# A change to a kernel

A Trainium2 kernel in Tile. Each change is traced through the code before it is run; then its result is given, and at the end why.

## The inputs

From the reference program:

~~~python
kernel_name = 'mk_seq_postln_d1_jaxref_r8_310f0e'
~~~

The reference program's inputs, by name, type and shape:

~~~text
L0_attn_x: float32 [16, 512, 128]
L0_attn_Wq: float32 [128, 128]
L0_attn_Wk: float32 [128, 128]
L0_attn_Wv: float32 [128, 128]
L0_attn_Wo: float32 [128, 128]
L0_attn_G1: float32 [128, 8]
L0_attn_G2: float32 [8, 128]
L0_attn_gamma: float32 [128]
L0_attn_beta: float32 [128]
L0_attn_theta: float32 [16, 1, 8]
L0_ffn_router_w: float32 [8, 128]
L0_ffn_rg: float32 [8, 128, 512]
L0_ffn_ru: float32 [8, 128, 512]
L0_ffn_rd: float32 [8, 512, 128]
L0_ffn_sg: float32 [128, 1024]
L0_ffn_su: float32 [128, 1024]
L0_ffn_sd: float32 [1024, 128]
~~~

## The kernel

This version passes the check below. Parts that the changes do not touch are left out, as marked.

~~~python
import math
from contextlib import ExitStack
import concourse.bass as bass
import concourse.tile as tile
from concourse import mybir
from concourse.bass import ds, ts
from concourse.masks import make_identity
from concourse._compat import with_exitstack
F32 = mybir.dt.float32
I32 = mybir.dt.int32
AF = mybir.ActivationFunctionType
ALU = mybir.AluOpType
AX = mybir.AxisListType
PSUM = bass.MemoryType.PSUM
DRAM = bass.MemoryType.DRAM
ORDERED = {mybir.EngineType.PE, mybir.EngineType.Activation, mybir.EngineType.DVE, mybir.EngineType.Pool}
P = 128
B, N, D = 16, 512, 128
NC = N // P
T = B * N
NT = T // P
E, CAP, IR, IS = 8, 1280, 512, 1024
NS = CAP // P
NSLOT = E * CAP
# ... lines 25 to 29 left out
C1 = 102944.0 / 2 ** 14
C2 = 2.0 * math.pi - C1
MAGIC = 1.5 * 2.0 ** 23
PI_BELOW = 3.141592
HALF = P // 2
# ... lines 35 to 55 left out
):
    nc = tc.nc
    outv = out.rearrange("(t p) d -> p t d", p=P)
    keep = ctx.enter_context(tc.tile_pool(name="keep", bufs=1))
    dram = ctx.enter_context(tc.tile_pool(name="dram", bufs=1, space=DRAM))
    small = ctx.enter_context(tc.tile_pool(name="small", bufs=4))
    hp = ctx.enter_context(tc.tile_pool(name="hid", bufs=3))
# ... lines 63 to 65 left out
    ident = keep.tile([P, P], F32, name="ident")
# ... lines 67 to 73 left out
    base = x1T.rearrange("p (t d) -> p t d", d=D)
# ... lines 75 to 77 left out
    count = keep.tile([P, E], F32, name="count")
# ... lines 79 to 82 left out
    def ln_stats(src, mv, n):
        st = small.tile([P, n, 6], F32, tag="st", name="st")
# ... lines 85 to 96 left out
        nc.scalar.activation(root, var, AF.Sqrt, bias=eps_col)
# ... lines 98 to 100 left out
    def shared_steps(b):
# ... lines 102 to 104 left out
        half = IS // P // 2
        def gate_half(i):
            if i % half == 0:
                h[i // half] = hp.tile([P, half, N], F32, tag="h", name=f"h_{b}_{i}")
# ... lines 109 to 118 left out
        def up_half(i):
            pool, tag = home["u"]
            pu = pool.tile([P, N], F32, tag=tag, name=f"pu_{b}_{i}")
            nc.tensor.matmul(pu, su_sb[:, ts(i, P)], seq, start=True, stop=True)
            nc.vector.tensor_tensor(h[i // half][:, i % half, :], h.pop(("s", i)), pu, ALU.mult)
            latest[0] = h[i // half][:, i % half, 0:1]
        def down_half(c, k):
            if k == 0:
                pool, tag = home["d"]
                h["d"] = pool.tile([P, D], F32, tag=tag, name=f"pd_{b}_{c}")
            pd = h["d"]
            for i in range(k * half, k * half + half):
                nc.tensor.matmul(
                    pd, h[k][:, i - k * half, ts(c, P)], sd_sb[:, i, :], start=(i == 0), stop=(i == IS // P - 1)
                )
            if k == 1:
                t = b * NC + c
                nc.vector.tensor_tensor(base[:, t, :], pd, x1[:, t, 0:D], ALU.add)
                done.add(t)
# ... lines 138 to 147 left out
    latest = [None]
    UP_NS, DOWN_NS = 860, 890
    def shared_order(seqs):
        steps, behind = [], []
        for b in seqs:
            up, down = shared_steps(b)
            steps += up[:4] + behind + up[4:]
            behind = down
        return steps + behind
    feed = shared_order(range(B))
    groups = [(0, 6), (6, 12), (12, 16)]
    with ExitStack() as ph:
        cst = ph.enter_context(tc.tile_pool(name="cst", bufs=1))
        wk1 = ph.enter_context(tc.tile_pool(name="wk1", bufs=1))
# ... lines 162 to 171 stand in the diff
            xts[b] = xT = wk2.tile([P, NC, P + HALF], F32, tag="xT", name=f"xT_{b}")
            nc.sync.dma_start(xT, xt[b])
        def load_x(b):
            xs[b] = x_sb = xp.tile([P, NC, D], F32, tag="x_sb", name=f"x_{b}")
            nc.sync.dma_start(x_sb, x[b].rearrange("(c p) d -> p c d", p=P))
        ordered = ExitStack()
        ordered.enter_context(tc.manual_schedule(engines=ORDERED))
        if True:
            th_row = cst.tile([1, D + HALF], F32, name="th_row")
            nc.scalar.dma_start(th_row, theta.unsqueeze(0))
            W = cst.tile([P, 512], F32, name="W")
            nc.scalar.dma_start(W, wqkv)
            g1t_sb = cst.tile([8, D], F32, name="g1t_sb")
            nc.sync.dma_start(g1t_sb, g1t)
            g2_sb = cst.tile([8, D], F32, name="g2_sb")
            nc.sync.dma_start(g2_sb, g2)
            xts[0] = wk2.tile([P, NC, P + HALF], F32, tag="xT", name="xT_0")
            nc.sync.dma_start(xts[0][:, 0:1], xt[0, :, 0:1])
            nc.sync.dma_start(xts[0][:, 1:], xt[0, :, 1:])
            ones = cst.tile([P, P], F32, name="ones")
            nc.vector.memset(ones, 1.0)
            zcol = cst.tile([P, 1], F32, name="zcol")
            nc.vector.memset(zcol, 0.0)
            half_pi = cst.tile([P, 1], F32, name="half_pi")
            nc.vector.memset(half_pi, math.pi / 2)
            by_turn = cst.tile([1, P], F32, name="by_turn")
            nc.vector.memset(by_turn, 1.0 / (2.0 * math.pi))
            warm = cst.tile([P, 1], F32, name="warm")
            nc.scalar.activation(warm, half_pi, AF.Silu)
            load_x(0)
            wo_sb = cst.tile([P, D], F32, name="wo_sb")
            rw_sb = cst.tile([P, 32], F32, name="rw_sb")
            nc.vector.memset(rw_sb, 0.0)
            gam = cst.tile([P, D], F32, name="gam")
            bet = cst.tile([P, D], F32, name="bet")
            load_xT(1)
            nc.sync.dma_start(wo_sb, wo)
            nc.sync.dma_start(rw_sb[:, 0:E], router_t)
            nc.sync.dma_start(gam, gamma.partition_broadcast(P))
            nc.sync.dma_start(bet, beta.partition_broadcast(P))
            load_x(1)
            posi = cst.tile([P, NC], I32, name="posi")
            nc.gpsimd.iota(posi, pattern=[[P, NC]], base=0, channel_multiplier=1)
            pos = cst.tile([P, 2, NC], F32, name="pos")
            nc.vector.tensor_copy(pos[:, 0, :], posi)
            posj = cst.tile([P, NC], I32, name="posj")
            for at, of in ((0, HALF), (HALF, 0)):
                nc.gpsimd.iota(posj[at : at + HALF, :], pattern=[[P, NC]], base=of, channel_multiplier=1)
# ... lines 220 to 229 stand in the diff
            pth = ps_w.tile([P, M], F32, tag="w", name="pth")
            nc.tensor.matmul(pth, ones[0:1, :], th_row, start=True, stop=True)
            ptu = ps_w.tile([P, M], F32, tag="w", name="ptu")
            nc.tensor.matmul(ptu, by_turn, th_row, start=True, stop=True)
            pg = ps_w.tile([P, D], F32, tag="w", name="pg12")
            nc.tensor.matmul(pg, g1t_sb, g2_sb, start=True, stop=True)
            cst_tok = cst.tile([P, NC, 2, 16, 2, 8], F32, name="cst_tok")
            scratch = hp.tile([P, 10, M], F32, tag="h", name="scratch")
            turns_of = wk1.tile([P, M], F32, tag="o", name="turns_of")
            th_sb = wk1.tile([P, M], F32, tag="w", name="th_sb")
            both = (slice(0, D), 0), (slice(D, M), 1)
            def linear(c, th):
                for m, order in both:
# ... lines 243 to 285 stand in the diff
            bmask = cst.tile([P, 64], F32, name="bmask")
            nc.gpsimd.memset(bmask, 1.0)
            same_head = bmask.rearrange("p (a i u d) -> p a i u d", i=2, u=2, d=8)
            nc.gpsimd.affine_select(
                same_head, same_head, pattern=[[-64, 2], [-16, 2], [-32, 2], [0, 8]], compare_op=ALU.is_ge, fill=0.0,
                base=0, channel_multiplier=1,
            )
            nc.gpsimd.affine_select(
                same_head, same_head, pattern=[[64, 2], [16, 2], [32, 2], [0, 8]], compare_op=ALU.is_ge, fill=0.0,
                base=15, channel_multiplier=-1,
            )
            for at in (0, HALF):
                rows = causal[at : at + HALF, :]
# ... lines 299 to 305 stand in the diff
            startrow = cst.tile([P, E], F32, name="startrow")
            goes_on = {}
            for n in sorted({(b1 - b0) * NC for b0, b1 in groups}):
                goes_on[n] = cst.tile([P, E, n + 1], F32, name=f"goes_on{n}")
            tri = cst.tile([P, P], F32, name="tri")
            toki = cst.tile([P, NT], I32, name="toki")
# ... lines 312 to 321 stand in the diff
            nc.gpsimd.affine_select(
# ... lines 323 to 475 stand in the diff
            po = ps_w.tile([P, NC, D], F32, tag="w", name=f"po_{b}")
            for c in range(NC):
                nc.tensor.matmul(po[:, c, :], oT[:, ts(c, P)], wo_sb, start=True, stop=True)
            nc.gpsimd.tensor_tensor(x_sb, x_sb, bet.unsqueeze(1).to_broadcast([P, NC, D]), ALU.add)
            yield
            o = wk1.tile([P, NC, D], F32, tag="o", name=f"o_{b}")
            nc.vector.scalar_tensor_tensor(o, gate, 1.0, po, ALU.add, ALU.mult)
            yield
            mv = small.tile([P, NC, 2], F32, tag="mv", name="mv")
            ln_stats(o, mv, NC)
            r = rstd_of(mv[:, :, 1], NC, LN_EPS)
            yield
            w = wk1.tile([P, NC, D], F32, tag="w", name=f"w_{b}")
            nb1 = small.tile([P, NC], F32, tag="nb1", name="nb1")
            nc.vector.scalar_tensor_tensor(nb1, mv[:, :, 0], -1.0, r, ALU.mult, ALU.mult)
            for c in range(NC):
                nc.scalar.activation(
                    w[:, c, :], o[:, c, :], AF.Identity, bias=nb1[:, c : c + 1], scale=r[:, c : c + 1]
# ... lines 494 to 497 left out
            nc.vector.tensor_tensor(w, w, gam.unsqueeze(1).to_broadcast([P, NC, D]), ALU.mult)
            nc.vector.tensor_tensor(w, w, x_sb, ALU.add)
# ... lines 500 to 506 left out
            nc.vector.scalar_tensor_tensor(nb, mv2[:, :, 0], -1.0, r2, ALU.mult, ALU.mult)
            def normed_rows(*chunks):
                for c in chunks:
                    nc.scalar.activation(
                        x1[:, b * NC + c, 0:D], w[:, c, :], AF.Identity, bias=nb[:, c : c + 1], scale=r2[:, c : c + 1]
                    )
            normed_rows(0, 1)
            sq = small.tile([P, NC], F32, tag="sq", name="sq")
            nc.vector.tensor_tensor(sq, r2, r2, ALU.mult)
            nc.vector.tensor_tensor(sq, sq, mv2[:, :, 1], ALU.mult)
            nc.vector.tensor_scalar(sq, sq, RMS_EPS, None, ALU.add)
            nc.gpsimd.tensor_tensor(rms[:, mine], sq, neghalf[:, :NC], ALU.pow)
            yield
            normed_rows(2, 3)
            yield
            px1 = ps_w.tile([P, N], F32, tag="w", name=f"px1_{b}")
# ... lines 523 to 528 stand in the diff
                nc.tensor.matmul(
                    plg[32 * c : 32 * c + 32, :], rw_sb, x1T[:, ds(b * N + c * P, P)], start=True, stop=True
                )
            lg = wk1.tile([P, P], F32, tag="lg", name=f"lg_{b}")
            nc.scalar.copy(lg, plg)
            yield
            yield
            plt = ps_w.tile([P, NC, 32], F32, tag="w", name=f"plt_{b}")
            nc.tensor.transpose(plt.rearrange("p c e -> p (c e)"), lg, ident)
            nc.vector.tensor_copy(logits[:, mine, :], plt[:, :, 0:E])
            normed.add(b)
        def route(b0, b1):
            t0, n = b0 * NC, (b1 - b0) * NC
            mine = slice(t0, t0 + n)
            def wide(name):
                return rp.tile([P, n, E], F32, tag=name, name=f"{name}_{b0}")
            def narrow(name):
                return rp.tile([P, n], F32, tag=name, name=f"{name}_{b0}")
            def by_token(t):
                return t.unsqueeze(2).to_broadcast([P, n, E])
            def by_expert(t):
                return t.unsqueeze(1).to_broadcast([P, n, E])
            prob = wide("prob")
            nc.vector.tensor_tensor(prob, logits[:, mine, :], by_token(rms[:, mine]), ALU.mult)
            yield
            top = narrow("top")
# ... lines 555 to 557 left out
            yield "exp"
            nc.scalar.activation(prob, prob, AF.Exp)
            yield "wait"
            tot = narrow("tot")
            nc.vector.tensor_reduce(tot, prob, AX.X, ALU.add)
# ... lines 563 to 565 left out
            nc.vector.tensor_tensor(prob, prob, by_token(tot), ALU.mult)
            yield
            nc.vector.scalar_tensor_tensor(prob, prob, FLT_MIN, prob, ALU.is_ge, ALU.mult)
            yield
            tops = rp.tile([P, 2, n], F32, tag="tops", name=f"tops_{b0}")
            hots = rp.tile([P, 2, n, E], F32, tag="hots", name=f"hots_{b0}")
# ... lines 572 to 590 left out
            both = narrow("both")
# ... lines 592 to 599 left out
            yield "wait"
# ... lines 601 to 604 left out
            tots = rp.tile([P, E, n + 1], F32, tag="tots", name=f"tots_{b0}")
            nc.scalar.copy(tots[:, :, 1:], pin[:, 1].rearrange("p t e -> p e t"))
            inside = rp.tile([P, n, E], F32, tag="sel", name=f"inside_{b0}")
            nc.scalar.copy(inside, pin[:, 0])
            nc.vector.tensor_copy(tots[:, :, 0], count)
            yield
            sums = rp.tile([P, E, n + 1], F32, tag="sums", name=f"sums_{b0}")
            nc.vector.tensor_tensor_scan(
                sums.rearrange("p e t -> p (e t)"), goes_on[n].rearrange("p e t -> p (e t)"),
                tots.rearrange("p e t -> p (e t)"), 0.0, ALU.mult, ALU.add,
            )
            yield
            rank = rp.tile([P, n, E], F32, tag="prob", name=f"rank_{b0}")
            nc.vector.tensor_tensor(rank, sums[:, :, :n].rearrange("p e t -> p t e"), inside, ALU.add)
            nc.vector.tensor_copy(count, sums[:, :, n])
            yield
            nc.vector.tensor_tensor(tmp, rank, by_expert(startrow), ALU.add)
            yield
            nc.vector.scalar_tensor_tensor(tmp, rank, float(CAP), tmp, ALU.is_lt, ALU.mult)
            yield
            nc.vector.tensor_tensor(hots, hots, tmp.unsqueeze(1).to_broadcast([P, 2, n, E]), ALU.mult)
            yield
            slot = rp.tile([P, 2, n], F32, tag="slot", name=f"slot_{b0}")
            nc.vector.tensor_reduce(slot, hots, AX.X, ALU.add)
            yield
            nc.vector.tensor_scalar(idx[:, :, mine], slot, float(NSLOT), None, ALU.add)
            scatters.extend((k, t) for t in range(t0, t0 + n) for k in range(2))
        def scatter(k, t):
            i = nc.gpsimd.indirect_dma_start(
                out=xg_dram[:, :],
                out_offset=bass.IndirectOffsetOnAxis(ap=idx[:, k, t : t + 1], axis=0),
                in_=x1[:, t, :],
                in_offset=None,
                bounds_check=NSLOT - 1,
                oob_is_err=False,
            )
            tc.declare_no_dep(i.ins, group="scatter", reason="rows of different slots")
            tc.add_to_no_dep_group("scatter", i.ins)
        beat = cst.tile([P, 1], F32, name="beat")
        def scatter_behind(column=None):
            if scatters:
                if column is not None:
# ... lines 647 to 652 stand in the diff
        def advance(gens, slot=None):
            for g in list(gens):
                if told.get(id(g)) == slot:
                    told[id(g)] = next(g, gens)
# ... lines 657 to 671 stand in the diff
                g = todo[0][1]
                if told.get(id(g)) not in (None, slot):
                    return
                r = told[id(g)] = next(g, todo)
                if r is todo:
                    todo.pop(0)
                    del told[id(g)]
                if r is not None:
                    return
        def stopped(*what):
            if todo and told.get(id(todo[0][1])) in what:
                told[id(todo[0][1])] = None
# ... lines 684 to 779 stand in the diff
                    fill(fills.pop(0))
                t += 1
        ordered.close()
    with ExitStack() as ph:
        wp = ph.enter_context(tc.tile_pool(name="wexp", bufs=2))
        ep = ph.enter_context(tc.tile_pool(name="eio", bufs=2))
        esp = ph.enter_context(tc.tile_pool(name="esil", bufs=3))
        yp = ph.enter_context(tc.tile_pool(name="yrow", bufs=6))
        gp = ph.enter_context(tc.tile_pool(name="gath", bufs=3))
        fp = ph.enter_context(tc.tile_pool(name="fin", bufs=3))
        ps_g = ph.enter_context(tc.tile_pool(name="ps_g", bufs=3, space=PSUM))
        ps_d = ph.enter_context(tc.tile_pool(name="ps_d", bufs=2, space=PSUM))
# ... lines 792 to 794 left out
        def load_expert(e):
# ... lines 796 to 801 left out
            xg = wp.tile([P, NS, R], F32, tag="xg", name=f"xg_{e}")
            nc.sync.dma_start(xg, xg_dram[ts(e, CAP), :].rearrange("(c p) d -> p c d", p=P))
            got[e] = rg_sb, ru_sb, rd_sb, xg
        xgTs, targets, taken = {}, {}, {}
        def clear_rows(e, o0, n):
            if o0 == 0:
                taken[e] = ok = ep.tile([P, 2, NS], I32, tag="ok", name=f"ok_{e}")
                nc.vector.tensor_scalar(ok[:, 0], slotno, count[:, e : e + 1], -1.0, ALU.is_lt, ALU.mult)
                nc.vector.tensor_scalar(ok[:, 1], slotno, count[:, e : e + 1], float(NOBODY), ALU.is_ge, ALU.mult)
            here = slice(o0 // P, (o0 + n) // P)
            rows = got[e][3][:, here, :].bitcast(I32)
            nc.vector.tensor_tensor(
                rows, rows, taken[e][:, 0, here].unsqueeze(2).to_broadcast([P, n // P, R]), ALU.bitwise_and
            )
        def turn_rows(e, o0, n):
            if o0 == 0:
                xgTs[e] = ep.tile([P, CAP], F32, tag="xgT", name=f"xgT_{e}")
            xg = got[e][3]
            pt = ps_d.tile([P, N], F32, tag="d", name=f"ept_{e}_{o0}")
# ... lines 821 to 823 left out
        def targets_of(e):
            xg = got[e][3]
            mine = float(E - e)
            second = ep.tile([P, NS], F32, tag="second", name=f"second_{e}")
            nc.vector.tensor_scalar(second, xg[:, :, D + 1], mine, None, ALU.not_equal)
            to = ep.tile([P, NS], I32, tag="to", name=f"to_{e}")
# ... lines 830 to 836 left out
        def back(e, h, o0, c):
            to, wt = targets[e]
            at = o0 // P + c
# ... lines 840 to 861 left out
        def add_up(b):
            for k in range(2):
                t0 = b * NC
                m = sum(t in done for t in range(t0, t0 + NC))
                for to, c0, c1 in ((base[:, :, :], 0, m), (x1[:, :, 0:D], m, NC)):
                    if c0 < c1:
                        rows = to[:, t0 + c0 : t0 + c1, :]
# ... lines 869 to 875 left out
        def finish_lot(lot):
# ... lines 877 to 885 left out
            at = begun
# ... lines 887 to 890 left out
            at = begun
# ... lines 892 to 903 left out
        with tc.manual_schedule(engines=ORDERED):
# ... lines 905 to 919 left out
            for e in range(E):
                rg_sb, ru_sb, rd_sb, _ = got[e]
# ... lines 922 to 952 left out
            while feed or ends:
                if feed:
                    _, _, f = feed.pop(0)
# ... lines 956 to 976 left out
def kernel(**inputs):
# ... lines 978 to 987 left out
    first = _np.concatenate([a["Wq"].reshape(D, 16, 8), no_gate, kv[:, :, 0].reshape(D, 16, 8)], axis=2)
# ... lines 989 to 1017 left out
~~~

## The check

Each version is built for the chip and then run in the instruction-level simulator with its race detector on. The run must end, and the outputs must be finite and agree with the reference within bounds. A version can fail by a data race, a semaphore race, a deadlock, NaN or inf, wrong values, a read of memory that it has not written, or a refusal by the build. The simulator fills memory that was never written with NaN and refuses most reads of bytes that still belong to an earlier tile. Tile gives a tile its slot at its first write; tiles of one tag take their slots in the order in which the code first writes them, while other ready work may be reordered; a deadlock over slots is found when the kernel is built.

## Change 1, to the kernel above

~~~diff
--- before.py
+++ after.py
@@ -162,10 +162,10 @@
         wk2 = ph.enter_context(tc.tile_pool(name="wk2", bufs=2))
         wk3 = ph.enter_context(tc.tile_pool(name="wk3", bufs=3))
         xp = ph.enter_context(tc.tile_pool(name="xp", bufs=4))
-        etp = ph.enter_context(tc.tile_pool(name="etp", bufs=8))
+        etp = ph.enter_context(tc.tile_pool(name="etp", bufs=4))
         rp = ph.enter_context(tc.tile_pool(name="route", bufs=1))
-        ps_e = ph.enter_context(tc.tile_pool(name="ps_e", bufs=4, space=PSUM))
-        ps_w = ph.enter_context(tc.tile_pool(name="ps_w", bufs=4, space=PSUM))
+        ps_q = ph.enter_context(tc.tile_pool(name="ps_q", bufs=1, space=PSUM))
+        ps_w = ph.enter_context(tc.tile_pool(name="ps_w", bufs=6, space=PSUM))
         home.update(g=(ps_w, "w"), u=(ps_w, "w"), d=(ps_w, "w"))
         xs, xts = {}, {}
         def load_xT(b):
@@ -220,10 +220,8 @@
             nc.vector.tensor_copy(pos[:, 1, :], posj)
             rowi = cst.tile([P, 1], I32, name="rowi")
             nc.gpsimd.iota(rowi, pattern=[[0, 1]], base=0, channel_multiplier=1)
-            NVP = 4
-            vpads = [cst.tile([P, 8, 2, 40], F32, name=f"vpad{i}") for i in range(NVP)]
-            for vp in vpads[:2]:
-                nc.gpsimd.memset(vp, 0.0)
+            vpads = [cst.tile([P, 2, 8, 2, 40], F32, name=f"vpad{i}") for i in range(2)]
+            nc.gpsimd.memset(vpads[0], 0.0)
             def nought(tile_, n):
                 nc.scalar.copy(tile_, zcol.to_broadcast([P, n]))
             M = D + HALF
@@ -243,43 +241,57 @@
                     nc.scalar.activation(
                         scratch[:, NC + c, m], th[:, m], AF.Copy, scale=pos[:, order, c : c + 1]
                     )
-            linear(0, pth)
-            linear(1, pth)
+            for c in range(2):
+                linear(c, pth)
             nc.scalar.copy(
                 W[:, 0:384].rearrange("p (h n) -> p h n", n=24)[:, :, 8:16], pg.rearrange("p (h d) -> p h d", d=8)
             )
             nc.scalar.copy(th_sb, pth)
-        def angles(c, turns):
-            a, k = scratch[:, c], scratch[:, 8 + c % 2]
-            for m, order in both:
-                nc.vector.tensor_scalar(a[:, m], turns[:, m], pos[:, order, c : c + 1], MAGIC, ALU.mult, ALU.add)
+            for c in range(2, NC):
+                linear(c, th_sb)
+        def angles(q, turns):
+            two = slice(2 * q, 2 * q + 2)
+            a, k = scratch[:, two], scratch[:, 8:10]
+            for c in range(2):
+                for m, order in both:
+                    nc.vector.tensor_scalar(
+                        a[:, c, m], turns[:, m], pos[:, order, 2 * q + c : 2 * q + c + 1], MAGIC, ALU.mult, ALU.add
+                    )
+            yield
             nc.vector.tensor_scalar(k, a, MAGIC, None, ALU.subtract)
-            nc.vector.scalar_tensor_tensor(a, k, -C1, scratch[:, NC + c], ALU.mult, ALU.add)
+            yield
+            nc.vector.scalar_tensor_tensor(
+                a, k, -C1, scratch[:, NC + 2 * q : NC + 2 * q + 2], ALU.mult, ALU.add
+            )
+            yield
             nc.vector.scalar_tensor_tensor(a, k, -C2, a, ALU.mult, ALU.add)
             nc.vector.tensor_scalar(k, a, -PI_BELOW, PI_BELOW, ALU.max, ALU.min)
+            yield
         def by_twos(heads):
             return heads.rearrange("p (a u i) s d -> p a u i s d", u=2, i=2)
-        def sines(c):
-            nc.scalar.activation(scratch[:, NC + c], scratch[:, c], AF.Abs)
-            for s, (from_, scale, bias) in enumerate(
-                [(scratch[:, NC + c], -1.0, half_pi), (scratch[:, 8 + c % 2], 1.0, 0.0)]
-            ):
+        def sines(q):
+            two = slice(2 * q, 2 * q + 2)
+            sizes = scratch[:, NC + 2 * q : NC + 2 * q + 2]
+            nc.scalar.activation(sizes, scratch[:, two], AF.Abs)
+            for s, (from_, scale, bias) in enumerate([(sizes, -1.0, half_pi), (scratch[:, 8:10], 1.0, 0.0)]):
                 nc.scalar.activation(
-                    cst_tok[:, c, 0, :, s, :], from_[:, 0:D].rearrange("p (h d) -> p h d", d=8), AF.Sin,
+                    cst_tok[:, two, 0, :, s, :], from_[:, :, 0:D].rearrange("p c (h d) -> p c h d", d=8), AF.Sin,
                     scale=scale, bias=bias,
                 )
-                nc.scalar.activation(
-                    by_twos(cst_tok[:, c, 1])[:, :, 1, :, s, :],
-                    from_[:, D:].rearrange("p (a i d) -> p a i d", i=2, d=8), AF.Sin, scale=scale, bias=bias,
-                )
-        def same(c):
-            to, of = (by_twos(cst_tok[:, c, a])[:, :, 0].rearrange("p a i s d -> p a (i s d)") for a in (1, 0))
-            nc.vector.tensor_copy(to, of)
+                for c in range(2):
+                    nc.scalar.activation(
+                        by_twos(cst_tok[:, 2 * q + c, 1])[:, :, 1, :, s, :],
+                        from_[:, c, D:].rearrange("p (a i d) -> p a i d", i=2, d=8), AF.Sin, scale=scale, bias=bias,
+                    )
+        def same(q):
+            for c in range(2 * q, 2 * q + 2):
+                to, of = (by_twos(cst_tok[:, c, a])[:, :, 0].rearrange("p a i s d -> p a (i s d)") for a in (1, 0))
+                nc.vector.tensor_copy(to, of)
         if True:
             causal = cst.tile([P, HALF], F32, name="causal")
-            angles(0, ptu)
+            for _ in angles(0, ptu):
+                pass
             nc.vector.tensor_copy(turns_of, ptu)
-            angles(1, turns_of)
             par = cst.tile([P, 2], F32, name="par")
             nc.gpsimd.tensor_tensor(causal[:, 0:1], scratch[:, 8, 0:1], zcol, ALU.mult)
             nc.gpsimd.memset(causal, 1.0)
@@ -299,7 +311,7 @@
                 nc.gpsimd.affine_select(
                     rows, rows, pattern=[[1, HALF]], compare_op=ALU.is_ge, fill=0.0, base=0, channel_multiplier=-1
                 )
-            nc.gpsimd.memset(vpads[2], 0.0)
+            nc.gpsimd.memset(vpads[1], 0.0)
             expi = cst.tile([P, E], I32, name="expi")
             expf = cst.tile([P, E], F32, name="expf")
             first = cst.tile([P, E], F32, name="first")
@@ -312,10 +324,6 @@
             sloti = cst.tile([P, NS], I32, name="sloti")
         def constants_of_routing():
             nc.gpsimd.iota(expi, pattern=[[1, E]], base=0, channel_multiplier=0)
-            nc.vector.tensor_copy(expf, expi)
-            nc.vector.tensor_scalar(first, expf, -1.0, float(E), ALU.mult, ALU.add)
-            nc.vector.tensor_scalar(startrow, expf, float(CAP), float(-NSLOT), ALU.mult, ALU.add)
-            nc.vector.memset(count, 0.0)
             for g in goes_on.values():
                 nc.gpsimd.memset(g, 1.0)
                 nc.gpsimd.memset(g[:, :, 0], 0.0)
@@ -323,153 +331,173 @@
                 tri, ones, pattern=[[1, P]], compare_op=ALU.is_gt, fill=0.0, base=0, channel_multiplier=-1
             )
             nc.gpsimd.iota(toki, pattern=[[P, NT]], base=0, channel_multiplier=1)
+            nc.gpsimd.iota(sloti, pattern=[[P, NS]], base=0, channel_multiplier=1)
+        def constants_as_numbers():
+            nc.vector.tensor_copy(expf, expi)
+            nc.vector.tensor_scalar(first, expf, -1.0, float(E), ALU.mult, ALU.add)
+            nc.vector.tensor_scalar(startrow, expf, float(CAP), float(-NSLOT), ALU.mult, ALU.add)
+            nc.vector.memset(count, 0.0)
             nc.vector.tensor_copy(x1[:, :, D], toki)
-            nc.gpsimd.iota(sloti, pattern=[[P, NS]], base=0, channel_multiplier=1)
             nc.vector.tensor_copy(slotno, sloti)
-        def beginning_done(t):
-            if t == 2:
-                constants_of_routing()
         y_rows = y_dram.rearrange("(p q r s) d -> q p r (s d)", p=P, r=2, s=N // D)
         def fill(i):
             nc.sync.dma_start(y_rows[i], zero.unsqueeze(1).to_broadcast([P, 2, N]))
         fills = list(range(2 * T * D // (P * 2 * N)))
-        hats, qkt, ets, mids, lasts, gates, oTs = {}, {}, {}, {}, {}, {}, {}
-        def project(t):
-            products(t)
-            squash(t)
-            gate(t)
-            spread(t)
-            if t == NC - 1:
-                sines(t)
-            turn(t)
+        hats, qkt, ets, states, gates, oTs = {}, {}, {}, {}, {}, {}
+        NP = NT // 2
+        both_chunks = slice(0, 2)
         pqs, qks = {}, {}
-        def products(t):
-            b, c = divmod(t, NC)
-            pqs[t] = pq = ps_w.tile([P, 16, 32], F32, tag="w", name=f"pq_{t}")
-            nc.tensor.matmul(
-                pq[:, :, 0:24], xts[b][:, c, 0:P], W[:, 0:384].rearrange("p (h n) -> p h n", n=24), start=True, stop=True
-            )
-            nc.tensor.matmul(
-                pq[:, :, 24:32], xts[b][:, c, HALF:], W[:, 384:].rearrange("p (h n) -> p h n", n=8), start=True, stop=True
-            )
-        def squash(t):
-            pq = pqs[t]
-            qks[t] = qk = wk2.tile([P, 2 * D], F32, tag="qk", name=f"qk_{t}")
-            nc.scalar.activation(qk[:, 0:D].rearrange("p (h d) -> p h d", d=8), pq[:, :, 0:8], AF.Silu)
+        def products(p):
+            b, q = divmod(p, 2)
+            pqs[p] = pq = ps_q.tile([P, 2, 16, 32], F32, tag="q", name=f"pq_{p}")
+            for c in range(2):
+                xT = xts[b][:, 2 * q + c]
+                nc.tensor.matmul(
+                    pq[:, c, :, 0:24], xT[:, 0:P], W[:, 0:384].rearrange("p (h n) -> p h n", n=24), start=True, stop=True
+                )
+                nc.tensor.matmul(
+                    pq[:, c, :, 24:32], xT[:, HALF:], W[:, 384:].rearrange("p (h n) -> p h n", n=8), start=True, stop=True
+                )
+        def squash(p, chunks=both_chunks):
+            pq = pqs[p][:, chunks]
+            if p not in qks:
+                qks[p] = wk1.tile([P, 2, 2 * D], F32, tag="qk", name=f"qk_{p}")
+            qk = qks[p][:, chunks]
+            nc.scalar.activation(qk[:, :, 0:D].rearrange("p c (h d) -> p c h d", d=8), pq[:, :, :, 0:8], AF.Silu)
             for u in range(2):
                 nc.scalar.activation(
-                    qk[:, D:].rearrange("p (a u i d) -> p a u i d", u=2, i=2, d=8)[:, :, u],
-                    pq[:, 0:8, 16 + 8 * u : 24 + 8 * u].rearrange("p (a i) d -> p a i d", i=2), AF.Silu,
-                )
-        def gate(t):
-            b, c = divmod(t, NC)
-            pq = pqs[t]
-            if c == 0:
+                    qk[:, :, D:].rearrange("p c (a u i d) -> p c a u i d", u=2, i=2, d=8)[:, :, :, u],
+                    pq[:, :, 0:8, 16 + 8 * u : 24 + 8 * u].rearrange("p c (a i) d -> p c a i d", i=2), AF.Silu,
+                )
+        def gate(p):
+            b, q = divmod(p, 2)
+            if q == 0:
                 gates[b] = wk2.tile([P, NC, D], F32, tag="gate", name=f"gate_{b}")
             nc.scalar.activation(
-                gates[b][:, c, :].rearrange("p (h d) -> p h d", d=8), pq[:, :, 8:16], AF.Tanh, scale=0.5
-            )
-        def spread(t):
-            pq = pqs[t]
-            vp, v = vpads[t % NVP], pq[:, 8:16, 16:32].rearrange("p k (u d) -> p k u d", u=2)
+                gates[b][:, 2 * q : 2 * q + 2, :].rearrange("p c (h d) -> p c h d", d=8), pqs[p][:, :, :, 8:16],
+                AF.Tanh, scale=0.5,
+            )
+        def spread(p):
+            vp, v = vpads[p % 2], pqs.pop(p)[:, :, 8:16, 16:32].rearrange("p c k (u d) -> p c k u d", u=2)
             for half in range(2):
                 mine = slice(HALF * half, HALF * half + HALF)
                 for u in range(2):
-                    nc.scalar.copy(vp[mine, :, half ^ u, 8 * u : 8 * u + 8], v[mine, :, u, :])
-        def turn(t):
-            c, qk = t % NC, qks.pop(t)
-            if t < NC:
-                same(t)
-            hats[t] = hat = wk2.tile([P, 2, 2 * D], F32, tag="hat", name=f"hat_{t}")
+                    nc.scalar.copy(vp[mine, :, :, half ^ u, 8 * u : 8 * u + 8], v[mine, :, :, u, :])
+        def turn(p, chunks=both_chunks):
+            q = p % 2
+            if p not in hats:
+                hats[p] = wk2.tile([P, 2, 2, 2 * D], F32, tag="hat", name=f"hat_{p}")
+            mine = slice(2 * q + chunks.start, 2 * q + chunks.stop)
             nc.vector.tensor_tensor(
-                hat.rearrange("p a (h s d) -> p (a h) s d", s=2, d=8),
-                qk.rearrange("p (h d) -> p h d", d=8).unsqueeze(2).to_broadcast([P, 32, 2, 8]),
-                cst_tok[:, c].rearrange("p a h s d -> p (a h) s d"),
+                hats[p][:, chunks].rearrange("p c a (h s d) -> p (c a h) s d", s=2, d=8),
+                qks[p][:, chunks].rearrange("p c (h d) -> p (c h) d", d=8).unsqueeze(2).to_broadcast(
+                    [P, 32 * (chunks.stop - chunks.start), 2, 8]
+                ),
+                cst_tok[:, mine].rearrange("p c a h s d -> p (c a h) s d"),
                 ALU.mult,
             )
-        def turn_over(t):
-            hat = hats[t]
-            pt = ps_w.tile([P, 2, 2, P], F32, tag="w", name=f"pt_{t}")
-            for a in range(2):
+        def turn_over(p):
+            hat = hats[p]
+            pk = ps_w.tile([P, 2, 2, P], F32, tag="w", name=f"pk_{p}")
+            pt = ps_w.tile([P, 2, 2, P], F32, tag="w", name=f"pt_{p}")
+            for to, a in ((pk, 1), (pt, 0)):
+                for c in range(2):
+                    for s in range(2):
+                        nc.tensor.transpose(to[:, c, s, :], hat[:, c, a, ts(s, P)], ident)
+            kT = wk1.tile([P, 2, 2, P], F32, tag="kT", name=f"kT_{p}")
+            nc.scalar.copy(kT, pk)
+            q2 = wk1.tile([P, 2, 2, 2, 2, HALF], F32, tag="q2", name=f"q2_{p}")
+            halves = pt.rearrange("p c s (h n) -> p (c s h) n", h=2)
+            for i in range(2):
+                nc.scalar.activation(
+                    q2.rearrange("p c s h i n -> p (c s h) i n")[:, :, i, :], halves, AF.Copy, scale=par[:, i : i + 1]
+                )
+            qT = wk2.tile([P, 2, 2, P], F32, tag="qT", name=f"qT_{p}")
+            nc.scalar.copy(qT, pt)
+            qkt[p] = (kT, q2, qT)
+        def remember(p):
+            q = p % 2
+            hat, vp = hats.pop(p), vpads[p % 2]
+            n = 4 if q == 0 else 3
+            pst = [ps_w.tile([P, 2, 2, 64], F32, tag="w", name=f"pst_{p}_{half}") for half in range(2)]
+            for c in range(2):
                 for s in range(2):
-                    nc.tensor.transpose(pt[:, a, s, :], hat[:, a, ts(s, P)], ident)
-            kT = wk2.tile([P, 2, P], F32, tag="kT", name=f"kT_{t}")
-            nc.scalar.copy(kT, pt[:, 1])
-            q2 = wk2.tile([P, 2, 2, 2, HALF], F32, tag="q2", name=f"q2_{t}")
-            halves = pt[:, 0].rearrange("p a (h n) -> p a h n", h=2)
-            for i in range(2):
-                nc.scalar.activation(q2[:, :, :, i, :], halves, AF.Copy, scale=par[:, i : i + 1])
-            qT = wk3.tile([P, 2, P], F32, tag="qT", name=f"qT_{t}")
-            nc.scalar.copy(qT, pt[:, 0])
-            qkt[t] = (kT, q2, qT)
-        def remember(t):
-            b, c = divmod(t, NC)
-            hat, vp = hats.pop(t), vpads[t % NVP]
-            pst = [ps_w.tile([P, 2, 64], F32, tag="w", name=f"pst_{t}_{half}") for half in range(2)]
-            for s in range(2):
-                for i in range(4):
-                    for half in range(2 if c + 1 < NC else 1):
-                        rows = slice(HALF * (half ^ i % 2), HALF * (half ^ i % 2) + HALF)
-                        nc.tensor.matmul(
-                            pst[half][32 * i : 32 * i + 32, s, :], hat[rows, 1, ds(s * P + 32 * i, 32)],
-                            vp[rows, 4 * s : 4 * s + 4, half, 0:16], start=True, stop=True,
-                        )
-            mask = bmask.unsqueeze(1).to_broadcast([P, 2, 64])
-            state = lasts.get(t - 1) if c > 0 else None
-            for half, kept in enumerate((mids, lasts) if c + 1 < NC else (mids,)):
-                kept[t] = new = wk3.tile([P, 2, 64], F32, tag=f"state{half}", name=f"state_{t}_{half}")
-                add = new if state is None else wk2.tile([P, 2, 64], F32, tag=f"add{half}", name=f"add_{t}_{half}")
-                nc.vector.tensor_tensor(add, pst[half], mask, ALU.mult)
-                if state is not None:
-                    nc.gpsimd.tensor_tensor(new, state, add, ALU.add)
-                state = new
-        def energies(t):
-            kT, q2, _ = qkt[t]
-            pes = {(a, half): ps_e.tile([P, 2, 2, HALF], F32, tag="e", name=f"pe_{t}_{a}_{half}")
-                   for a in range(2) for half in range(2)}
-            for s in range(2):
-                for g in range(4):
-                    rows = slice(32 * g, 32 * g + 32)
-                    for k in range(2):
-                        mine = slice(HALF * k, HALF * k + HALF)
-                        half = k ^ g % 2
-                        nc.tensor.matmul(
-                            pes[g // 2, half][mine, s], kT[rows, s, mine], q2[rows, s, half],
-                            start=(s == 0), stop=(s == 1),
-                        )
-            ets[t] = {}
+                    for i in range(4):
+                        for half in range(min(n - 2 * c, 2)):
+                            rows = slice(HALF * (half ^ i % 2), HALF * (half ^ i % 2) + HALF)
+                            nc.tensor.matmul(
+                                pst[half][32 * i : 32 * i + 32, c, s, :], hat[rows, c, 1, ds(s * P + 32 * i, 32)],
+                                vp[rows, c, 4 * s : 4 * s + 4, half, 0:16], start=True, stop=True,
+                            )
+            states[p] = st = wk2.tile([P, 4, 2, 64], F32, tag="state", name=f"state_{p}")
+            for half in range(2):
+                m = (n + 1 - half) // 2
+                mask = bmask.unsqueeze(1).unsqueeze(1).to_broadcast([P, m, 2, 64])
+                nc.vector.tensor_tensor(
+                    st.rearrange("p (c h) s v -> p c h s v", h=2)[:, 0:m, half], pst[half][:, 0:m], mask, ALU.mult
+                )
+        def sum_states(p):
+            q, st = p % 2, states[p]
+            if q > 0:
+                nc.gpsimd.tensor_tensor(st[:, 0], states[p - 1][:, 3], st[:, 0], ALU.add)
+            for h in range(1, 4 if q == 0 else 3):
+                nc.gpsimd.tensor_tensor(st[:, h], st[:, h - 1], st[:, h], ALU.add)
+        def energies(p):
+            kT, q2, _ = qkt[p]
+            pes = {(a, half): ps_w.tile([P, 2, 2, 2, HALF], F32, tag="w", name=f"pe_{p}_{a}_{half}")
+                   for half in range(2) for a in range(2)}
+            for c in range(2):
+                for s in range(2):
+                    for g in range(4):
+                        rows = slice(32 * g, 32 * g + 32)
+                        for k in range(2):
+                            mine = slice(HALF * k, HALF * k + HALF)
+                            half = k ^ g % 2
+                            nc.tensor.matmul(
+                                pes[g // 2, half][mine, c, s], kT[rows, c, s, mine], q2[rows, c, s, half],
+                                start=(c == 0 and s == 0), stop=(c == 1 and s == 1),
+                            )
+            ets[p] = {}
             for half in range(2):
                 for a in range(2):
-                    ets[t][a, half] = et = etp.tile([P, 2, 2, HALF], F32, tag="et", name=f"et_{t}_{a}_{half}")
+                    ets[p][a, half] = et = etp.tile([P, 2, 2, 2, HALF], F32, tag="et", name=f"et_{p}_{a}_{half}")
                     nc.vector.tensor_tensor(
-                        et.rearrange("p s i n -> p (s i) n"), pes[a, half].rearrange("p s i n -> p (s i) n"),
-                        causal.unsqueeze(1).to_broadcast([P, 4, HALF]), ALU.mult,
+                        et.rearrange("p c s i n -> p (c s i) n"), pes[a, half].rearrange("p c s i n -> p (c s i) n"),
+                        causal.unsqueeze(1).to_broadcast([P, 8, HALF]), ALU.mult,
                     )
-        def values(t):
-            b, c = divmod(t, NC)
-            et, vp = ets.pop(t), vpads[t % NVP].rearrange("p k h d -> p (k h d)")
-            _, _, qT = qkt.pop(t)
-            pout = ps_w.tile([P, P], F32, tag="w", name=f"pout_{t}")
-            for half in range(2):
-                cols = slice(HALF * half, HALF * half + HALF)
-                state = mids.pop(t) if half else lasts.pop(t - 1, None)
-                for g in (0, 2, 1, 3) if state is not None else ():
-                    s, a = divmod(g, 2)
-                    nc.tensor.matmul(
-                        pout[32 * g : 32 * g + 32, cols], state[:, s, ts(a, 32)], qT[:, s, cols],
-                        start=(half == 0), stop=False,
-                    )
-                for i in range(2):
-                    for g in (0, 2, 1, 3):
+        def values(p):
+            b, q = divmod(p, 2)
+            et = ets.pop(p)
+            _, _, qT = qkt.pop(p)
+            pout = ps_w.tile([P, 2, P], F32, tag="w", name=f"pout_{p}")
+            begun_ = False
+            for c in range(2):
+                vp = vpads[p % 2][:, c].rearrange("p k h d -> p (k h d)")
+                for half in range(2):
+                    cols = slice(HALF * half, HALF * half + HALF)
+                    h = 2 * c + half
+                    state = states[p][:, h - 1] if h > 0 else states[p - 1][:, 3] if q > 0 else None
+                    for g in (0, 2, 1, 3) if state is not None else ():
                         s, a = divmod(g, 2)
-                        at = 40 * (2 * (2 * g + i) + half) - 16 * i
                         nc.tensor.matmul(
-                            pout[32 * g : 32 * g + 32, cols], vp[:, at : at + 32], et[a, half][:, s, i, :],
-                            start=(c == 0 and half == 0 and i == 0), stop=(half == 1 and i == 1),
+                            pout[32 * g : 32 * g + 32, c, cols], state[:, s, ts(a, 32)], qT[:, c, s, cols],
+                            start=not begun_, stop=False,
                         )
-            if c == 0:
+                    begun_ = begun_ or state is not None
+                    for i in range(2):
+                        for g in (0, 2, 1, 3):
+                            s, a = divmod(g, 2)
+                            at = 40 * (2 * (2 * g + i) + half) - 16 * i
+                            nc.tensor.matmul(
+                                pout[32 * g : 32 * g + 32, c, cols], vp[:, at : at + 32], et[a, half][:, c, s, i, :],
+                                start=not begun_, stop=(h == 3 and i == 1),
+                            )
+                        begun_ = True
+            if q > 0:
+                states.pop(p - 1)
+            if q == 0:
                 oTs[b] = wk2.tile([P, N], F32, tag="oT", name=f"oT_{b}")
-            nc.scalar.copy(oTs[b][:, ts(c, P)], pout)
+            nc.scalar.copy(oTs[b][:, ts(q, 2 * P)], pout)
         def after(b):
             mine = slice(b * NC, b * NC + NC)
             oT, gate, x_sb = oTs.pop(b), gates.pop(b), xs.pop(b)
@@ -523,6 +551,7 @@
             for c in range(NC):
                 nc.tensor.transpose(px1[:, ts(c, P)], x1[:, b * NC + c, 0:D], ident)
             nc.scalar.copy(x1T[:, ts(b, N)], px1)
+            ready[b] = place[0] + 2
             yield "narrow"
             plg = ps_w.tile([P, P], F32, tag="w", name=f"plg_{b}")
             for c in range(NC):
@@ -647,6 +676,7 @@
                     nc.gpsimd.tensor_tensor(beat, column, neghalf[:, 0:1], ALU.mult)
                 scatter(*scatters.pop(0))
         scatters = []
+        place = [0]
         ready = {}
         turns, todo, told = [], [], {}
         normed = set()
@@ -657,15 +687,11 @@
                     if told[id(g)] is gens:
                         gens.remove(g)
                         del told[id(g)]
-        def shared(t, n=1):
-            ns = 0
-            for _ in range(n):
-                if feed and ready.get(feed[0][0], 10 ** 9) <= t:
-                    _, took, f = feed.pop(0)
-                    f()
-                    ns += took
-            return ns
-        def sprinkle(t, n, slot=None):
+        def shared():
+            place[0] += 1
+            if feed and ready.get(feed[0][0], 10 ** 9) <= place[0]:
+                feed.pop(0)[2]()
+        def sprinkle(n, slot=None):
             for _ in range(n):
                 if not todo or todo[0][0] not in normed:
                     return
@@ -684,96 +710,110 @@
                 return True
             return False
         if True:
+            rest = angles(1, turns_of)
             products(0)
-            products(1)
+            squash(0, slice(0, 1))
             sines(0)
-            squash(0)
+            squash(0, slice(1, 2))
+            next(rest)
+            same(0)
             turn(0)
             nc.vector.tensor_scalar(rowi, rowi, 16, None, ALU.bitwise_and)
             bitf = cst.tile([P, 1], F32, name="bitf")
             nc.vector.tensor_copy(bitf, rowi)
             nc.vector.tensor_scalar(par[:, 0:1], bitf, -1.0 / 16, 1.0, ALU.mult, ALU.add)
             nc.vector.tensor_scalar(par[:, 1:2], bitf, 1.0 / 16, None, ALU.mult)
-            nc.vector.memset(vpads[3], 0.0)
+            gate(0)
             spread(0)
-            gate(0)
-            linear(2, th_sb)
+            turn_over(0)
+            for _ in rest:
+                pass
+            products(1)
+            remember(0)
+            sum_states(0)
+            squash(1)
             sines(1)
-            turn_over(0)
-            angles(2, turns_of)
-            remember(0)
-            squash(1)
+            energies(0)
+            same(1)
             turn(1)
+            gate(1)
             spread(1)
-            gate(1)
-            energies(0)
-            products(2)
-            sines(2)
-            squash(2)
-            spread(2)
-            gate(2)
-            turn(2)
             turn_over(1)
-            remember(1)
-            linear(3, th_sb)
-            angles(3, turns_of)
             nc.vector.tensor_scalar(wo_sb, wo_sb, 0.5, None, ALU.mult)
-            for t in range(1, NT + 1):
-                coming, here, left = 0 <= t + 2 < NT, 0 <= t < NT, 0 <= t - 1 < NT
+            for p in range(1, NP + 1):
+                coming, here = p + 1 < NP, p < NP
                 stopped("wait")
                 if coming:
-                    if (t + 2) % NC == 0 and 2 <= (t + 2) // NC + 1 < B:
-                        load_xT((t + 2) // NC + 1)
-                        load_x((t + 2) // NC + 1)
-                    project(t + 2)
-                if t == 2:
+                    b, q = divmod(p + 1, 2)
+                    if q == 0 and 2 <= b + 1 < B:
+                        load_xT(b + 1)
+                        load_x(b + 1)
+                    products(p + 1)
+                    squash(p + 1)
+                    gate(p + 1)
+                if p == 1:
                     nc.sync.dma_start(sg_sb, sg)
                     nc.sync.dma_start(su_sb, su)
                     nc.sync.dma_start(sd_sb, sd.rearrange("(c p) d -> p c d", p=P))
-                shared(t)
-                sprinkle(t, 1)
-                if 0 <= t + 1 < NT:
-                    turn_over(t + 1)
-                shared(t)
+                shared()
+                if coming:
+                    turn(p + 1)
                 advance(turns)
+                sprinkle(2)
+                values(p - 1)
+                advance(turns, "narrow")
                 if here:
-                    energies(t)
-                if stopped("exp"):
-                    sprinkle(t, 1)
-                if left:
-                    values(t - 1)
-                if left:
-                    scatter_behind(oTs[(t - 1) // NC][:, ds((t - 1) % NC * P, 1)])
-                    scatter_behind()
-                if 0 <= t + 1 < NT:
-                    remember(t + 1)
-                advance(turns, "narrow")
-                advance(turns)
-                sprinkle(t, 3)
-                beginning_done(t)
-                if left and (t - 1) % NC == NC - 1:
-                    b = (t - 1) // NC
+                    remember(p)
+                    energies(p)
+                if coming:
+                    spread(p + 1)
+                scatter_behind(ets[p][0, 0][:, 0, 0, 0, 0:1] if here else latest[0])
+                scatter_behind()
+                if here:
+                    sum_states(p)
+                if p % 2 == 0:
+                    b = p // 2 - 1
                     turns.append(after(b))
-                    ready[b] = t + 7
                     for b0, b1 in groups:
                         if b == b1 - 1:
                             todo.append((b, route(b0, b1)))
-            t, over, waited = NT + 1, 12, 0
-            zero = vpads[0].rearrange("p a b d -> p (a b d)")[:, 0:N]
+                shared()
+                advance(turns)
+                sprinkle(2)
+                shared()
+                stopped("wait")
+                if coming:
+                    turn_over(p + 1)
+                advance(turns)
+                sprinkle(2)
+                if stopped("exp"):
+                    sprinkle(1)
+                shared()
+                if scatters:
+                    scatter_behind(latest[0])
+                    scatter_behind()
+                advance(turns)
+                sprinkle(2)
+                if p == 6:
+                    constants_of_routing()
+                if p == 7:
+                    constants_as_numbers()
+            t, over, waited = 1, 12, 0
+            zero = vpads[0].rearrange("p c a b d -> p (c a b d)")[:, 0:N]
             nought(zero, N)
             while turns or todo or scatters or fills or over:
                 if not (turns or todo or scatters or fills):
                     over -= 1
-                shared(t)
+                shared()
                 waited = waited + 1 if todo and told.get(id(todo[0][1])) == "wait" else 0
                 if waited > 3:
                     stopped("wait")
                 if stopped("exp"):
-                    sprinkle(t, 1)
+                    sprinkle(1)
                 if t % 2 == 0:
                     advance(turns, "narrow")
                     advance(turns)
-                sprinkle(t, 2 - t % 2)
+                sprinkle(2 - t % 2)
                 if t % 2 == 0:
                     scatter_behind(latest[0])
                 if t % 4 == 1 and fills:
~~~

### Trace

1. The hunks, in order.
 - Pools: `etp` goes 8 to 4. `ps_e` (4) and `ps_w` (4) become `ps_q` (1) and `ps_w` (6).
 - `vpads`: four [P,8,2,40] tiles become two [P,2,8,2,40].
 - `angles`, `sines` and `same` work on chunk pairs.
 - The memset of `vpads[2]` becomes one of `vpads[1]`.
 - Routing constants split into two functions.
 - `products` through `values` are rewritten per pair `p`: tags q, qk, hat, kT, q2, qT, state, et, w.
 - `ready[b]` moves into `after`; `place` counts `shared` calls.
 - `shared` and `sprinkle` lose `t`.
 - The prologue and main loop are reordered.

2. PSUM space. `pq` is [P,2,16,32] F32: 1024 x 4 = 4096 bytes, two banks. `ps_w` tiles are at most 512 fp32 (`pes` 2x2x2x64 = 512), one bank each. 2 + 6 = 8 banks, so it fits. Each matmul writes `pq[:, c, ...]`, inside one bank.

3. SBUF growth.
 - hat: 2x2 KiB to 2x4 (+4).
 - qk: 2x1 to 1x2. kT: 2x1 to 1x2. q2: 2x2 to 1x4. No growth.
 - qT: 3x1 to 2x2 (+1).
 - state and add: 3+2 KiB to 2x2 (-1).
 - et: 8x1 to 4x2. vpads: 4x2560 = 10240 = 2x5120.
 - Net growth is about 4 KiB a partition. Pool sizes in left-out lines prevent a full total.

4. Constants. Does the second pair clobber the first's `k = scratch[:, 8:10]`? `sines(0)` reads it before `next(rest)`, which writes only `scratch[:, 2:4]`; the `k` subtract comes with `for _ in rest`, later still. `linear(2)` and `linear(3)` fill scratch 6 and 7 from `th_sb` before `angles(1)` reads 6:8. `sines(0)` overwrites 4:6, used only by `angles(0)`. `same(0)` and `same(1)` precede their turns.

5. `ps_q` has one slot. In the prologue `spread(0)`, last reader of `pq_0`, precedes `products(1)`; `spread(1)` precedes the loop's `products(2)`. At p=15, `products(16)` follows `spread(16-1)` from p=14. At p=31 `coming` is false. No later PE instruction is needed to free the slot.

6. Operand shapes. The Trainium skill's page on DVE scalar operands describes a tensor_tensor layout with three 3-D patterns. `turn` gives (c a h)=64, s=2, d=8; the state mask gives m, 2, 64; `energies` gives 8, 64: three free dims at most. `squash` is wider on ScalarE: c, a, i, d = 2,4,2,8. The SBUF page names a 4-D layout with partitions counted separately. On output i and d merge (stride 8 over 8), and on input a and i merge, so three free dims are left.

7. Accumulation bits in `values`. The PSUM page says `first_mm` clears the bank's bits in the written quadrants, and that a later matmul overwrites clear columns and adds on set ones. For q=0, h=0, i=0 all four g get `start=True`, because `begun_` changes after the g loop. i=1 adds. h=1 reaches new columns with clear bits, so its state product overwrites and both i add. For q=1, h=0 the state product starts. No second start reaches a quadrant.

8. `energies`: the start is at c=0, s=0 only. For tile (a, half), rows 0..63 come from g=2a+half and rows 64..127 from the other g, so each quadrant sees one start and one row group. The four (c,s) column blocks are disjoint: every element is written once. `remember` uses `start=True` each time with no accumulation; cleared bits cost nothing.

9. State indices. q=0: n=4, so m=2 and 2, filling h=0..3. q=1: n=3, m=2 and 1, filling h=0..2; `pst[1]` chunk 1 is neither written nor read. `values` reads h-1 up to 2, and `states[p-1][:, 3]` only for odd p, whose predecessor has four entries. `sum_states` on GpSimd touches SBUF only.

10. SBUF rotation.
 - State: `remember(p)` follows `values(p-1)`, so the p-2 tile has no reader left.
 - et: `values(p-1)` reads the four before `energies(p)` writes four.
 - kT and q2: `turn_over(p+1)` follows `energies(p)`.
 - qT p-1 is read before p+1 is written.
 - hat p-1 was last read by `remember(p-1)`.
 - `vpads[(p+1)%2]` is rewritten after `values(p-1)`, and only in its nonzero fields; the largest `at` is 584, plus 32 = 616 of 640.

11. Can `ps_w` starve? `pd` may stay open between two `shared()` calls. A routing `pin` may stay open across a yield; its lines are left out. `energies` then needs four: 1+1+4 = 6, exactly the pool. Could `po` make a seventh? `after(b)` is appended after `energies(p)`; its `po` is made at the next `advance(turns)` and consumed at the following one, after `turn_over`, which adds `pk` and `pt`: at most 5. `pst` is freed by DVE work issued before the energy multiplies, so the fourth `pes` waits on nothing behind itself. No cycle on these lines.

12. `base` aliases `x1T`. Could `down_half` overwrite columns before `plg` reads them? `ready[b] = place[0] + 2` is set before `yield "narrow"`. A main trip has four `shared()` calls and one narrow advance. The printed order puts the sequence's whole `up` list, at least eight steps, then four of the next (for any but the last), before its downs. The `plg` matmuls come earlier in program order, tail included.

13. Routing constants appear at p=6 and p=7. The first route needs b=5, appended at p=12, so `count`, `tri`, `goes_on` and token numbers exist. At p=32 `here` is false and `scatter_behind(latest[0])` replaces the et column; `None` is handled. `zero` takes 512 of 1280 columns after all readers. None of the removed names `mids`, `lasts`, `NVP` or `beginning_done` survives in printed code; left-out lines cannot be checked for `ps_e`.

14. `after` pipelining: `gate` b is consumed in trip 2b+2, and its slot is next wanted in trip 2b+3. `w` and `o` of b finish before b+1 reaches its fourth step in trip 2b+5. x loads have four slots.

15. Weighing: no certain fault emerges. The riskiest access is the four-bank `pes` allocation in a six-slot `ps_w`; the placing of `turns.append(after(b))` after `energies(p)`, which keeps `po` out, closes it. The residue is hidden space and names. A pass is the likelier outcome.

Verdict before the run: it passes the check (chance of passing: 75 in 100).

### Result

The version passed the check. It also gave the right result on a Trainium2 chip.

## Why change 1 passed

A near version deadlocked:

~~~text
DeadlockException: Deadlock detected!
Tile xT_6_1948 (needed by I-1949, InstDMACopy from kernel.py::173) is waiting for a slot of tag 'xT' of pool 'wk2' (bufs=2); all of that tag's slots are held by xT_4_1098, xT_5_1517.
Tile x_6_1950 (needed by I-1951, InstDMACopy from kernel.py::176) is waiting for a slot of tag 'x_sb' of pool 'xp' (bufs=4); all of that tag's slots are held by x_2_404, x_3_731, x_4_1100, x_5_1519.
Tile gate_4_1530 (needed by I-1531, InstActivation from kernel.py::376) is waiting for a slot of tag 'gate' of pool 'wk2' (bufs=2); all of that tag's slots are held by gate_2_742, gate_3_1111.
[cut]
~~~

From that version to this one (the hunks that bear on the fault; 2 others are left out):

~~~diff
--- before.py
+++ after.py
@@ -770,4 +772,10 @@
                 if here:
                     sum_states(p)
+                if p % 2 == 0:
+                    b = p // 2 - 1
+                    turns.append(after(b))
+                    for b0, b1 in groups:
+                        if b == b1 - 1:
+                            todo.append((b, route(b0, b1)))
                 shared()
                 advance(turns)
@@ -791,10 +799,4 @@
                 if p == 7:
                     constants_as_numbers()
-                if p % 2 == 0:
-                    b = p // 2 - 1
-                    turns.append(after(b))
-                    for b0, b1 in groups:
-                        if b == b1 - 1:
-                            todo.append((b, route(b0, b1)))
             t, over, waited = 1, 12, 0
             zero = vpads[0].rearrange("p c a b d -> p (c a b d)")[:, 0:N]
~~~

The easiest place to break is the two-slot `gate` rotation. ScalarE writes sequence b+2's gate at the start of trip 2b+3, in `gate(p + 1)`. VectorE's last read of sequence b's gate, `nc.vector.scalar_tensor_tensor(o, gate, 1.0, po, ALU.add, ALU.mult)`, must not stand behind work that needs ScalarE to get past that write.

Here `turns.append(after(b))` stands after `sum_states(p)`, with three plain `advance(turns)` calls left in trip 2b+2. The first makes `po` and the second makes `o`. So `o_2` is ordered in trip 6, before `gate_4` in trip 7.

The near version appended at the trip's end. `po_2` and `o_2` then came in trip 7, after `gate(8)`. The message says `gate_4_1530` waits while `gate_2_742` and `gate_3_1111` hold the slots.

The printed part of the message does not name the rest of the cycle. The order alone does not close it: the near version had the same order at `gate_2` and `gate_3` and got past both. Likely ScalarE, stopped at `gate_4`, could not empty `pout_6` or shared-expert PSUM tiles. With `po_2` also open across `energies(7)`, too few `ps_w` slots were then left for its four `pes`, whose multiplies stand before `o_2` on VectorE. The `xT_6` and `x_6` waits look like consequences.

The rule comes from the code (`manual_schedule(engines=ORDERED)`, tag `gate` with two buffers) and the message. The earlier passing kernel appended at t = 4b+4 and reached that gate only at t = 4b+6.

The trace in hindsight. The forecast was right. Step 14 decided it: `gate` b is consumed in trip 2b+2 and its slot is wanted in trip 2b+3, which recounts correctly as trips 6 and 7 for `gate_2` and `gate_4`. Steps 11 and 15 picked the right line, the append, and credited it with keeping `po` out of `energies`. That is true of the code, since the near version makes `po_2` before `energies(7)` and reads it after, but the printed message does not show it; step 14 held the gate order that the message shows.



Steps 3, 11 and 13 rested partly on left-out lines. The result settles their doubts over space, PSUM slots and hidden names.

To carry over. When a change enlarges loop trips in a hand-ordered schedule, compare the trip of each rotating tile's last read with the trip that first writes its slot again. If the write is issued first, check whether the read depends on work behind that write on the same engine.
